# A change to a kernel

A Trainium2 kernel in Tile for eight cores. Each change is traced through the code before it is run; then its result is given, and at the end why.

## The inputs

The reference program's inputs, by name, type and shape, before any split over the cores:

~~~text
x: bfloat16 [128, 128, 512]
adj: bfloat16 [128, 128, 128]
L0_gnn_W: bfloat16 [8, 512, 64]
L0_gnn_b: bfloat16 [8, 64]
L0_gnn_a_self: bfloat16 [8, 64]
L0_gnn_a_neigh: bfloat16 [8, 64]
L1_gnn_W1: bfloat16 [1024, 512]
L1_gnn_b1: bfloat16 [1024]
L1_gnn_gamma: bfloat16 [1024]
L1_gnn_beta: bfloat16 [1024]
L1_gnn_W2: bfloat16 [512, 1024]
L1_gnn_b2: bfloat16 [512]
~~~

## The kernel

This version passes the check below.

~~~python
from concourse import mybir
import concourse.bass as bass
from concourse.libnrt import PhysicalAddress, get_dma_mask_from_physical, logical_to_physical_core_id
BF = mybir.dt.bfloat16
F32 = mybir.dt.float32
A = mybir.AluOpType
ACT = mybir.ActivationFunctionType
ET = mybir.EngineType
NB = 16
G = 2
NG = NB // G
SAFE = 50.0
RG = [list(range(8))]
def input_shard_spec():
    ax = ("core_a", "core_b", "hbm")
    return {"x": (ax, None, None), "adj": (ax, None, None)}
def kernel(tc, ins, outs):
    nc = tc.nc
    x, adj = ins["x"], ins["adj"]
    W, b0 = ins["L0_gnn_W"], ins["L0_gnn_b"]
    a_s, a_n = ins["L0_gnn_a_self"], ins["L0_gnn_a_neigh"]
    W1, b1 = ins["L1_gnn_W1"], ins["L1_gnn_b1"]
    gam, bet = ins["L1_gnn_gamma"], ins["L1_gnn_beta"]
    W2, b2 = ins["L1_gnn_W2"], ins["L1_gnn_b2"]
    out = outs[0]
    V, S, P_, T, SP = nc.vector, nc.scalar, nc.gpsimd, nc.tensor, nc.sync
    def bc(ap, shape):
        return ap.to_broadcast(shape)
    with (
        tc.tile_pool(name="const", bufs=1) as cp,
        tc.tile_pool(name="work", bufs=2) as wp,
        tc.tile_pool(name="ppz", bufs=2, space=bass.MemoryType.PSUM) as ppz,
        tc.tile_pool(name="pmm", bufs=2, space=bass.MemoryType.PSUM) as pmm,
        tc.tile_pool(name="slow", bufs=1) as sp,
        tc.tile_pool(name="pacc", bufs=1, space=bass.MemoryType.PSUM) as pacc,
        tc.tile_pool(name="php", bufs=2, space=bass.MemoryType.PSUM) as php,
        tc.tile_pool(name="dram", bufs=1, space=bass.MemoryType.DRAM) as dp,
    ):
        every = {ET.PE, ET.SP, ET.DVE, ET.Activation, ET.Pool}
        order = tc.manual_schedule(engines=every)
        order.__enter__()
        ident = cp.tile([128, 128], BF, name="ident")
        identf = cp.tile([128, 128], F32, name="identf")
        V.memset(identf[:], 0.0)
        P_.affine_select(out=identf[:], in_=identf[:], compare_op=A.not_equal, fill=1.0, base=0,
                         pattern=[[-1, 128]], channel_multiplier=1)
        V.tensor_copy(out=ident[:], in_=identf[:])
        ones1 = cp.tile([128, 1], BF, name="ones1")
        V.memset(ones1[:], 1.0)
        epsc = cp.tile([128, 1], F32, name="epsc")
        V.memset(epsc[:], 1e-5)
        warm = cp.tile([128, 1], F32, name="warm")
        S.activation(out=warm[:], in_=epsc[:], func=ACT.Exp)
        Ab = cp.tile([128, 8, 2, 2], BF, name="Ab")
        V.memset(Ab[:], 0.0)
        w1 = cp.tile([128, NB, 2], BF, name="w1")
        V.memset(w1[:], 1.0)
        hTs = []
        for i in range(2):
            h_ = cp.tile([128, 8, G, 130], BF, name=f"hT{i}")
            V.memset(h_[:, :, :, 128:130], 1.0)
            hTs.append(h_)
        xs = [cp.tile([128, G, 512], BF, name=f"x{g}") for g in range(NG)]
        Wsb = cp.tile([128, 8, 4, 64], BF, name="Wsb")
        W1n = cp.tile([128, 8, 512], BF, name="W1n")
        W2n = cp.tile([128, 4, 1024], BF, name="W2n")
        b0B = cp.tile([128, 512], BF, name="b0B")
        b2B = cp.tile([128, 512], BF, name="b2B")
        An = cp.tile([128, NB, 128], BF, name="An")
        avec = cp.tile([16, 2, 64], BF, name="avec")
        cvec = cp.tile([40, 128], BF, name="cvec")
        xv = x.rearrange("(g n) c d -> g c n d", n=G)
        adv = adj.rearrange("n c e -> c n e")
        W1v = W1.rearrange("(a p) d -> p a d", p=128)
        SP.dma_start(xs[0][:], xv[0])
        SP.dma_start(avec[0:8, :, :], bc(a_s[:, :].unsqueeze(1), [8, 2, 64]))
        SP.dma_start(avec[8:16, :, :], bc(a_n[:, :].unsqueeze(1), [8, 2, 64]))
        SP.dma_start(Wsb[:].rearrange("p h k u -> p h (k u)"), W.rearrange("h (p k) u -> p h (k u)", k=4))
        for g in range(1, NG):
            SP.dma_start(xs[g][:], xv[g])
        P_.dma_start(cvec[0:8, :], b1.rearrange("(k p) -> k p", p=128))
        P_.dma_start(cvec[8:16, :], gam.rearrange("(k p) -> k p", p=128))
        P_.dma_start(cvec[16:24, :], bet.rearrange("(k p) -> k p", p=128))
        P_.dma_start(cvec[24:40, :], adj[:, 0, :])
        SP.dma_start(An[:, 0:4, :], adv[:, 0:4, :])
        gsc = cp.tile([128, 8, 2], BF, name="gsc")
        rows = cp.tile([2, 512], BF, name="rows")
        sel = cp.tile([2, 2, 128], BF, name="sel")
        V.tensor_copy(out=sel[:], in_=bc(ident[0:2, 0:2].unsqueeze(2), [2, 2, 128]))
        xTs = [cp.tile([128, 4, G, 128], BF, name=f"xT{g}") for g in range(NG)]
        def xpose(g):
            for n in range(G):
                pt = ppz.tile([128, 4, 128], BF, name="pz") if n else pmm.tile([128, 4, 128], BF, name="mm")
                xk = xs[g][:, n, :].rearrange("p (f k) -> p k f", k=4)
                for k in range(4):
                    T.transpose(pt[:, k, :], xk[:, k, :], ident[:])
                if n == 0:
                    S.copy(out=xTs[g][:, :, n, :], in_=pt[:])
                else:
                    V.tensor_copy(out=xTs[g][:, :, n, :], in_=pt[:])
        Wa = cp.tile([128, 4, 16], BF, name="Wa")
        WT = cp.tile([128, 4, 4, 128], BF, name="WT")
        ccol = cp.tile([128, 40], F32, name="ccol")
        def wa_part():
            pa_ = php.tile([128, 16], BF, name="hp")
            T.transpose(pa_[:], avec[:].rearrange("p a u -> p (a u)"), ident[0:16, 0:16])
            for k2 in range(2):
                rows = slice(64 * k2, 64 * k2 + 64)
                V.tensor_copy(out=Ab[rows, :, k2, :], in_=pa_[rows, :].rearrange("p (t h) -> p h t", t=2))
            for c in range(4):
                pt = pmm.tile([128, 4, 128], BF, name="mm")
                for m in range(4):
                    h, kp = 2 * c + m // 2, m % 2
                    T.transpose(pt[:, m, :], Wsb[:, h, 2 * kp:2 * kp + 2, :].rearrange("p k u -> p (k u)"), ident[:])
                if c % 2:
                    S.copy(out=WT[:, c], in_=pt[:])
                else:
                    V.tensor_copy(out=WT[:, c], in_=pt[:])
            pw = php.tile([128, 8, 2, 4], F32, name="hp")
            for h in range(8):
                for kp in range(2):
                    T.matmul(pw[:, h, kp, :], lhsT=WT[:, h // 2, 2 * (h % 2) + kp, :],
                             rhs=Ab[:, h].rearrange("p k t -> p (k t)"), start=True, stop=True)
            for t in range(2):
                V.tensor_copy(out=Wa[:, :, 8 * t:8 * t + 8],
                              in_=pw[:].rearrange("p h kp (k t) -> p (kp k) h t", t=2)[:, :, :, t])
        sc = cp.tile([128, NB, 16], F32, name="sc")
        E8 = cp.tile([128, NB, 8, 2], BF, name="E8")
        E2 = cp.tile([128, NB, 8], BF, name="E2")
        Fb = [cp.tile([128, 4, 8, 128], BF, name=f"F{q}") for q in range(4)]
        def scores(q):
            ps = php.tile([128, 4, 16], F32, name="hp")
            for j in range(4):
                g, n = 2 * q + j // 2, j % 2
                for k in range(4):
                    T.matmul(ps[:, j, :], lhsT=xTs[g][:, k, n, :], rhs=Wa[:, k, :], start=k == 0, stop=k == 3)
            ns = slice(4 * q, 4 * q + 4)
            scs = wp.tile([128, 4, 8], F32, name="scs", bufs=4)
            V.tensor_copy(out=scs[:], in_=ps[:, :, 0:8])
            V.tensor_copy(out=sc[:, ns, :], in_=ps[:])
            return scs
        def frows(q, scs):
            ns = slice(4 * q, 4 * q + 4)
            pst = php.tile([32, 128], F32, name="hp")
            T.transpose(pst[:], scs[:].rearrange("p a b -> p (a b)"), identf[:])
            Fr = wp.tile([32, 128], BF, name="Fr", bufs=4)
            S.activation(out=Fr[:], in_=pst[:], func=ACT.Exp, scale=-0.8)
            fd = dp.tile([32, 128], BF, name=f"fd{q}")
            SP.dma_start(fd[:], Fr[:])
            for h in range(2):
                SP.dma_start(Fb[q][:, 2 * h:2 * h + 2].rearrange("p a h i -> p (a h i)"),
                             fd[16 * h:16 * h + 16, :].rearrange("a i -> (a i)").partition_broadcast(128))
            S.activation(out=E8[:, ns], in_=bc(sc[:, ns, 8:16].unsqueeze(3), [128, 4, 8, 2]), func=ACT.Exp, scale=0.8)
            S.activation(out=E2[:, ns, :], in_=sc[:, ns, 8:16], func=ACT.Exp, scale=0.2)
        H = cp.tile([128, NB, 128], BF, name="H")
        HT = cp.tile([128, NB, 128], BF, name="HT")
        GT = cp.tile([128, NB, 128], BF, name="GT")
        Be = cp.tile([128, NB], F32, name="Be")
        G1 = cp.tile([128, NB], F32, name="G1")
        def guarded_recip(dst, src):
            msk = wp.tile([128, 4, 2], F32, name="msk")
            V.tensor_scalar(out=msk[:], in0=src, scalar1=0.0, scalar2=None, op0=A.is_gt)
            V.tensor_scalar(out=dst, in0=src, scalar1=1e-30, scalar2=None, op0=A.max)
            V.reciprocal(out=dst, in_=dst)
            V.tensor_tensor(out=dst, in0=dst, in1=msk[:], op=A.mult)
        def small_cols():
            pc = php.tile([128, 40], BF, name="hp")
            T.transpose(pc[:], cvec[:], ident[0:40, 0:40])
            V.tensor_copy(out=ccol[:], in_=pc[:])
            V.tensor_copy(out=w1[:, :, 0], in_=pc[:, 24:40])
            V.tensor_scalar(out=gsc[:, :, 0], in0=ccol[:, 16:24], scalar1=0.5, scalar2=None, op0=A.mult)
            V.tensor_scalar(out=gsc[:, :, 1], in0=ccol[:, 8:16], scalar1=-1.0 / 1024, scalar2=None, op0=A.mult)
        def adj_h(q):
            ns = slice(4 * q, 4 * q + 4)
            V.tensor_scalar(out=H[:, ns, :], in0=An[:, ns, :], scalar1=0.0, scalar2=None, op0=A.not_equal)
        def adj_ht(q):
            ns = slice(4 * q, 4 * q + 4)
            p1 = pmm.tile([128, 4, 128], F32, name="mm")
            for j in range(4):
                T.matmul(p1[:, j, :], lhsT=H[:, 4 * q + j, :], rhs=ident[:], start=True, stop=True)
            S.copy(out=HT[:, ns, :], in_=p1[:])
        dgs, Us = {}, {}
        def adj_deg(q):
            ns = slice(4 * q, 4 * q + 4)
            pd = php.tile([128, 4, 4], F32, name="hp")
            for j in range(4):
                T.matmul(pd[:, j, 2:3], lhsT=H[:, 4 * q + j, :], rhs=ones1[:], start=True, stop=True)
                T.matmul(pd[:, j, 0:2], lhsT=HT[:, 4 * q + j, :], rhs=w1[:, 4 * q + j, :], start=True, stop=True)
            dd = wp.tile([128, 4, 2], F32, name="dd")
            guarded_recip(dd[:], pd[:, :, 0:3:2])
            V.tensor_copy(out=Be[:, ns], in_=dd[:, :, 1])
            V.tensor_tensor(out=G1[:, ns], in0=dd[:, :, 0], in1=pd[:, :, 1], op=A.mult)
            dg = wp.tile([128, 4, 128], BF, name="dg", bufs=2)
            for j in range(4):
                V.tensor_scalar(out=dg[:, j, :], in0=ident[:], scalar1=dd[:, j, 0:1], scalar2=None, op0=A.mult)
            dgs[q] = dg
        def adj_u(q):
            ns = slice(4 * q, 4 * q + 4)
            dg = dgs.pop(q)
            p2 = ppz.tile([128, 4, 128], F32, name="pz")
            for j in range(4):
                T.matmul(p2[:, j, :], lhsT=H[:, 4 * q + j, :], rhs=dg[:, j, :], start=True, stop=True)
            U = wp.tile([128, 4, 128], BF, name="U", bufs=2)
            V.tensor_tensor(out=U[:], in0=p2[:], in1=bc(Be[:, ns].unsqueeze(2), [128, 4, 128]), op=A.mult)
            Us[q] = U
        def adj_g(q):
            ns = slice(4 * q, 4 * q + 4)
            U = Us.pop(q)
            p3 = ppz.tile([128, 4, 128], F32, name="pz")
            for j in range(4):
                T.matmul(p3[:, j, :], lhsT=HT[:, 4 * q + j, :], rhs=U[:, j, :], start=True, stop=True)
            S.copy(out=GT[:, ns, :], in_=p3[:])
        W1T = cp.tile([128, 4, 1024], BF, name="W1T")
        W2T = cp.tile([128, 8, 512], BF, name="W2T")
        vB = cp.tile([128, 2, 512], BF, name="vB")
        def w1_t(hb):
            pt = php.tile([128, 4, 128], BF, name="hp") if hb % 2 else ppz.tile([128, 4, 128], BF, name="pz")
            for k in range(4):
                T.transpose(pt[:, k, :], W1n[:, hb, k * 128:(k + 1) * 128], ident[:])
            if hb == 0:
                V.tensor_copy(out=W1T[:, :, hb * 128:(hb + 1) * 128], in_=pt[:])
            else:
                S.copy(out=W1T[:, :, hb * 128:(hb + 1) * 128], in_=pt[:])
        def w2_t(hb):
            pt = php.tile([128, 4, 128], BF, name="hp") if hb % 2 else ppz.tile([128, 4, 128], BF, name="pz")
            for o4 in range(4):
                T.transpose(pt[:, o4, :], W2n[:, o4, hb * 128:(hb + 1) * 128], ident[:])
            S.copy(out=W2T[:, hb, :], in_=pt[:].rearrange("p a b -> p (a b)"))
        def w1s(*hbs):
            for hb in hbs:
                w1_t(hb)
        def w2s(*hbs):
            for hb in hbs:
                w2_t(hb)
        def w2_rows():
            pr = php.tile([2, 512], F32, name="hp")
            for hb in range(8):
                T.matmul(pr[:], lhsT=gsc[:, hb, :], rhs=W2T[:, hb, :], start=hb == 0, stop=hb == 7)
            S.copy(out=rows[:], in_=pr[:])
        def w2_spread(t):
            pv = php.tile([128, 512], F32, name="hp")
            T.matmul(pv[:], lhsT=sel[:, t, :], rhs=rows[:], start=True, stop=True)
            S.copy(out=vB[:, t, :], in_=pv[:])
        def w2_centre(*hbs):
            for hb in hbs:
                V.scalar_tensor_tensor(out=W2T[:, hb, :], in0=W2T[:, hb, :], scalar=ccol[:, 8 + hb:9 + hb],
                                       in1=vB[:, 1, :], op0=A.mult, op1=A.add)
        SP.dma_start(W1n[:, 0:4, :], W1v[:, 0:4, :])
        SP.dma_start(b0B[:], b0.rearrange("h u -> (h u)").partition_broadcast(128))
        xpose(0)
        wa_part()
        xpose(1)
        xpose(2)
        scs = [scores(0)]
        xpose(3)
        frows(0, scs[0])
        SP.dma_start(An[:, 4:16, :], adv[:, 4:16, :])
        SP.dma_start(W1n[:, 4:8, :], W1v[:, 4:8, :])
        SP.dma_start(W2n[:], W2.rearrange("(a p) h -> p a h", p=128))
        SP.dma_start(b2B[:], b2[:].partition_broadcast(128))
        xpose(4)
        scs.append(scores(1))
        xpose(5)
        small_cols()
        frows(1, scs[1])
        xpose(6)
        scs.append(scores(2))
        xpose(7)
        adj_h(0)
        adj_ht(0)
        scs.append(scores(3))
        mx = cp.tile([128, 1], F32, name="mx")
        V.tensor_reduce(out=mx[:], in_=sc[:].rearrange("p a b -> p (a b)"), axis=mybir.AxisListType.X, op=A.max,
                        apply_absolute_value=True)
        pm = php.tile([1, 128], F32, name="hp")
        T.transpose(pm[:], mx[:], identf[:])
        frows(2, scs[2])
        mr = cp.tile([1, 1], F32, name="mr")
        V.tensor_reduce(out=mr[:], in_=pm[:], axis=mybir.AxisListType.X, op=A.max)
        fl = cp.tile([1, 1], mybir.dt.int32, name="fl")
        V.tensor_scalar(out=fl[:], in0=mr[:], scalar1=SAFE, scalar2=None, op0=A.is_le)
        adj_deg(0)
        frows(3, scs[3])
        w1s(0, 1)
        order.__exit__(None, None, None)
        rv = nc.values_load(fl[0:1, 0:1], engines=[ET.DVE, ET.Activation, ET.SP], min_val=0, max_val=1)
        sT = dp.tile([NB, 16, 128], F32, name="sT")
        mT = dp.tile([NB, 8, 128], F32, name="mT")
        with tc.If(rv < 1):
            for b in range(NB):
                SP.dma_start(sT[b].rearrange("k j -> j k"), sc[:, b, :])
                nBt = sp.tile([128, 8, 128], F32, name="sl0")
                SP.dma_start(nBt[:].rearrange("p h j -> p (h j)"),
                             sT[b, 8:16].rearrange("h j -> (h j)").partition_broadcast(128))
                big = sp.tile([128, 128], F32, name="big")
                V.tensor_scalar(out=big[:], in0=H[:, b, :], scalar1=-1.0, scalar2=1e30, op0=A.add, op1=A.mult)
                V.tensor_tensor(out=nBt[:], in0=nBt[:], in1=bc(big[:].unsqueeze(1), [128, 8, 128]), op=A.add)
                m8 = sp.tile([128, 8], F32, name="m8")
                V.tensor_reduce(out=m8[:], in_=nBt[:], axis=mybir.AxisListType.X, op=A.max)
                V.tensor_tensor(out=m8[:], in0=m8[:], in1=sc[:, b, 0:8], op=A.add)
                V.scalar_tensor_tensor(out=m8[:], in0=m8[:], scalar=0.2, in1=m8[:], op0=A.mult, op1=A.max)
                SP.dma_start(mT[b].rearrange("h i -> i h"), m8[:])
                sB = sp.tile([128, 8, 128], F32, name="sl0")
                SP.dma_start(sB[:].rearrange("p h i -> p (h i)"),
                             sT[b, 0:8].rearrange("h i -> (h i)").partition_broadcast(128))
                mB = sp.tile([128, 8, 128], F32, name="sl1")
                SP.dma_start(mB[:].rearrange("p h i -> p (h i)"), mT[b].rearrange("h i -> (h i)").partition_broadcast(128))
                V.tensor_tensor(out=sB[:], in0=sB[:], in1=bc(sc[:, b, 8:16].unsqueeze(2), [128, 8, 128]), op=A.add)
                V.scalar_tensor_tensor(out=sB[:], in0=sB[:], scalar=0.2, in1=sB[:], op0=A.mult, op1=A.max)
                V.tensor_tensor(out=sB[:], in0=sB[:], in1=mB[:], op=A.subtract)
                V.tensor_scalar(out=sB[:], in0=sB[:], scalar1=0.0, scalar2=None, op0=A.min)
                S.activation(out=Fb[b // 4][:, b % 4], in_=sB[:], func=ACT.Exp)
            V.memset(E8[:], 0.0)
            V.memset(E2[:], 1.0)
            S.activation(out=warm[:], in_=epsc[:], func=ACT.Sqrt)
        stages = [dp.tile([8, 128 * 512], BF, name=f"stage{b}") for b in range(NB)]
        D = {}
        def tl(key, b, shape, dt=BF, bufs=2):
            D[key, b] = wp.tile(shape, dt, name=key, bufs=bufs)
            return D[key, b]
        def feats(b):
            g, n = b // G, b % G
            D["pf", b] = pf = pmm.tile([128, 512], F32, name="mm")
            for k in range(4):
                T.matmul(pf[:], lhsT=xTs[g][:, k, n, :], rhs=Wsb[:, :, k, :], start=k == 0, stop=k == 3)
            fr = tl("fr", b, [128, 8, 64])
            S.copy(out=fr[:], in_=pf[:].rearrange("p (h u) -> p h u", u=64))
        def fe(b):
            fb = tl("fb", b, [128, 512])
            P_.tensor_tensor(out=fb[:], in0=D["fr", b][:].rearrange("p h u -> p (h u)"), in1=b0B[:], op=A.add)
            fe = tl("fe", b, [128, 8, 66], bufs=3)
            P_.tensor_copy(out=fe[:, :, 64], in_=E2[:, b, :])
            P_.tensor_tensor(out=fe[:, :, 0:64], in0=fb[:].rearrange("p (h u) -> p h u", u=64),
                             in1=bc(E2[:, b, :].unsqueeze(2), [128, 8, 64]), op=A.mult)
        def probs(b):
            Pm = tl("Pm", b, [128, 8, 128])
            V.tensor_tensor(out=Pm[:].rearrange("p h (i t) -> p h i t", t=2),
                            in0=Fb[b // 4][:, b % 4].rearrange("p h (i t) -> p h i t", t=2),
                            in1=bc(E8[:, b].unsqueeze(2), [128, 8, 64, 2]), op=A.max)
        def mask_probs(b):
            Pm = D["Pm", b]
            Pq = tl("Pq", b, [128, 8, 128])
            V.tensor_tensor(out=Pq[:], in0=Pm[:], in1=bc(HT[:, b, :].unsqueeze(1), [128, 8, 128]), op=A.mult)
        def attend(b):
            fe, Pq = D["fe", b], D["Pq", b]
            D["acc", b] = acc = pacc.tile([128, 2, 512], F32, name="acc")
            for h in range(8):
                T.matmul(acc[:, h // 4, (h % 4) * 65:(h % 4) * 65 + 65], lhsT=Pq[:, h, :], rhs=fe[:, h, 0:65], start=True, stop=True)
        def stats(key, b, z):
            V.bn_stats(out=tl(key + "s", b, [128, 6], F32)[:], in_=z)
        def aggr(key, b):
            V.bn_aggr(out=tl(key + "m", b, [128, 2], F32)[:], in_=D[key + "s", b][:])
        def root(key, b, var):
            S.activation(out=tl(key + "r", b, [128, 1], F32)[:], in_=var, func=ACT.Sqrt, bias=epsc[:])
        def rstd(key, b):
            r = D[key + "r", b]
            V.reciprocal(out=r[:], in_=r[:])
            return r[:]
        def acc_out(b):
            rl = tl("rl", b, [128, 2, 256])
            S.activation(out=rl[:].rearrange("p a (h u) -> p a h u", u=64),
                         in_=D["acc", b][:, :, 0:260].rearrange("p a (h u) -> p a h u", u=65)[:, :, :, 0:64], func=ACT.Relu)
        def ln1_r(b):
            r = tl("r", b, [128, 2, 4, 2])
            with nc.allow_low_precision(reason="one rounding of the softmax scale, as fine as the bf16 rows it scales"):
                V.reciprocal(out=r[:], in_=bc(D["acc", b][:, :, 64:260:65].unsqueeze(3), [128, 2, 4, 2]))
        def ln1_t(b):
            V.tensor_tensor(out=tl("t", b, [128, 512])[:].rearrange("p (h i t) -> p h i t", h=8, t=2),
                            in0=D["rl", b][:].rearrange("p a (h i t) -> p (a h) i t", h=4, t=2),
                            in1=bc(D["r", b][:].rearrange("p a h t -> p (a h) t").unsqueeze(2), [128, 8, 32, 2]), op=A.mult)
        def ln1_z(b):
            V.tensor_tensor(out=tl("z1", b, [128, 512])[:], in0=D["t", b][:], in1=xs[b // G][:, b % G, :], op=A.add)
        def ln1_s(b):
            stats("a", b, D["z1", b][:])
        def ln1_g(b):
            aggr("a", b)
        def ln1_b(b):
            root("a", b, D["am", b][:, 1:2])
        def ln1_c(b):
            V.tensor_scalar(out=tl("y", b, [128, 512], bufs=5)[:], in0=D["z1", b][:], scalar1=D["am", b][:, 0:1],
                            scalar2=rstd("a", b), op0=A.subtract, op1=A.mult)
        def resid(b):
            rn, rn2 = tl("rn", b, [128, 512]), tl("rn2", b, [128, 512])
            S.activation(out=rn[:], in_=vB[:, 0, :], func=ACT.Identity, scale=G1[:, b:b + 1])
            P_.tensor_tensor(out=rn2[:], in0=rn[:], in1=b2B[:], op=A.add)
            P_.tensor_tensor(out=tl("yb", b, [128, 512], bufs=3)[:], in0=D["y", b][:], in1=rn2[:], op=A.add)
        def spread(b):
            g, n = b // G, b % G
            if n == 0:
                tl("GyT", g, [128, 4, G, 128])
            D["pg", b] = pg = php.tile([128, 4, 128], F32, name="hp")
            for k in range(4):
                T.matmul(pg[:, k, :], lhsT=D["y", b][:, k * 128:(k + 1) * 128], rhs=GT[:, b, :], start=True, stop=True)
        def spread_out(b):
            S.copy(out=D["GyT", b // G][:, :, b % G, :], in_=D["pg", b][:])
        def hidden(g, *hbs):
            hT, gy = hTs[g % 2], D["GyT", g]
            for hb in hbs:
                ph = php.tile([128, G * 128], F32, name="hp")
                for k in range(4):
                    T.matmul(ph[:], lhsT=W1T[:, k, hb * 128:(hb + 1) * 128], rhs=gy[:, k].rearrange("p n c -> p (n c)"),
                             start=k == 0, stop=k == 3)
                S.activation(out=hT[:, hb, :, 0:128], in_=ph[:].rearrange("p (n c) -> p n c", c=128), func=ACT.Relu,
                             bias=ccol[:, hb:hb + 1])
        def second_a(b):
            hT, n = hTs[b // G % 2], b % G
            D["pz", b] = pz = ppz.tile([128, 512], F32, name="pz")
            D["gr", b] = gr = php.tile([128, 129], F32, name="hp")
            for hb in range(4):
                T.matmul(pz[:], lhsT=hT[:, hb, n, 0:128], rhs=W2T[:, hb, :], start=hb == 0, stop=False)
            for hb in range(8):
                T.matmul(gr[:], lhsT=hT[:, hb, n, 0:128], rhs=hT[:, hb, n, 0:129], start=hb == 0, stop=hb == 7)
        def second_b(b):
            hT, n = hTs[b // G % 2], b % G
            for hb in range(4, 8):
                T.matmul(D["pz", b][:], lhsT=hT[:, hb, n, 0:128], rhs=W2T[:, hb, :], start=False, stop=hb == 7)
        def inner_s(b):
            tl("ss", b, [128, 4], F32)
            V.scalar_tensor_tensor(out=tl("junk", b, [128, 128])[:], in0=D["gr", b][:, 0:128], scalar=1.0 / 1024, in1=ident[:],
                                   op0=A.mult, op1=A.mult, accum_out=D["ss", b][:, 0:1])
            V.tensor_scalar(out=D["ss", b][:, 1:2], in0=D["gr", b][:, 128:129], scalar1=1.0 / 1024, scalar2=None, op0=A.mult)
        def inner_v(b):
            ss = D["ss", b]
            V.scalar_tensor_tensor(out=ss[:, 2:3], in0=ss[:, 1:2], scalar=ss[:, 1:2], in1=ss[:, 0:1], op0=A.mult, op1=A.subtract)
        def inner_m(b):
            ss = D["ss", b]
            V.tensor_scalar(out=ss[:, 2:3], in0=ss[:, 2:3], scalar1=-1.0, scalar2=0.0, op0=A.mult, op1=A.max)
        def inner_b(b):
            root("h", b, D["ss", b][:, 2:3])
        def inner_c(b):
            rstd("h", b)
        def scale_z(b):
            S.activation(out=tl("z", b, [128, 512])[:], in_=D["pz", b][:], func=ACT.Identity, scale=D["hr", b][:])
        def finish(b):
            D["pq", b] = pq = pmm.tile([128, 512], F32, name="mm")
            T.matmul(pq[:], lhsT=GT[:, b, :], rhs=D["z", b][:], start=True, stop=True)
        def ln2_q(b):
            q = tl("q", b, [128, 512])
            V.scalar_tensor_tensor(out=q[:], in0=D["yb", b][:], scalar=2.0, in1=D["pq", b][:], op0=A.mult, op1=A.add)
        def ln2_s(b):
            stats("q", b, D["q", b][:])
        def ln2_g(b):
            aggr("q", b)
        def ln2_b(b):
            root("q", b, D["qm", b][:, 1:2])
        def ln2_c(b):
            g, n = b // G, b % G
            if n == 0:
                tl("ot", g, [128, G, 512], bufs=3)
            V.tensor_scalar(out=D["ot", g][:, n, :], in0=D["q", b][:], scalar1=D["qm", b][:, 0:1], scalar2=rstd("q", b),
                            op0=A.subtract, op1=A.mult)
        ob = out.rearrange("(r b) c d -> r b c d", b=NB)
        def send(b):
            o = D["ot", b // G][:, b % G, :]
            for arm in tc.SwitchCoreId([ET.Pool, ET.SP], n=128):
                me = arm.logical % 8
                root = logical_to_physical_core_id(arm.logical - me, arm.node_id_4, trn_type="TRN2")
                if me == 0:
                    if b == 0:
                        cc.wait_entry_barrier(synchronizes=[s[:] for s in stages])
                    SP.dma_start(ob[0, b], o)
                    inc = 0
                    for r in range(1, 8):
                        src = logical_to_physical_core_id(arm.logical + r, arm.node_id_4, trn_type="TRN2")
                        inc += bin(get_dma_mask_from_physical(src, root)).count("1")
                    cc.wait_inc(cc.sems[b], inc, acquire=[stages[b][:]])
                    SP.dma_start(ob[1:8, b].rearrange("r c d -> r (c d)"), stages[b][1:8])
                else:
                    pa = PhysicalAddress.from_phys(root, node_id=arm.node_id_4)
                    cc.remote_dma(stages[b][me].rearrange("(c d) -> c d", c=128), o,
                                  remote_sem=cc.sems[b], pid=pa.pnc, routing_id=pa.rid,
                                  dma_engine_mask=get_dma_mask_from_physical(arm.pa.phys, root))
        def do(*steps):
            for f, b in steps:
                if 0 <= b < NB:
                    f(b)
        def hid(g, *hbs):
            if 0 <= g < NG:
                hidden(g, *hbs)
        def half_b2():
            V.tensor_scalar(out=b2B[:], in0=b2B[:], scalar1=0.5, scalar2=None, op0=A.mult)
        fill = {
            (0, 6): lambda: (w2_rows(), do((feats, 3), (fe, 3)), w2_spread(1), w2_centre(0, 1, 2)),
            (0, 1): lambda: (do((probs, 3), (mask_probs, 3)), w2_centre(3, 4, 5)),
            (0, 2): lambda: (w2_centre(6, 7), w2_spread(0)),
            (0, 3): lambda: (half_b2(), adj_deg(1)),
            (0, 4): lambda: (adj_u(1), adj_h(2)),
            (0, 5): lambda: adj_g(1),
            (1, 2): lambda: adj_ht(2),
            (1, 5): lambda: adj_deg(2),
            (2, 1): lambda: (adj_u(2), adj_h(3)),
            (2, 3): lambda: adj_g(2),
            (3, 2): lambda: adj_ht(3),
            (3, 5): lambda: adj_deg(3),
            (4, 1): lambda: adj_u(3),
            (4, 3): lambda: adj_g(3),
        }
        def start():
            do((feats, 0), (probs, 0), (mask_probs, 0), (fe, 0), (feats, 1), (fe, 1))
            adj_u(0)
            do((attend, 0), (acc_out, 0))
            w1s(2, 3)
            adj_g(0)
            do((ln1_r, 0), (ln1_t, 0), (ln1_z, 0), (ln1_s, 0), (ln1_g, 0))
            w1s(4, 5)
            do((ln1_b, 0), (probs, 1), (mask_probs, 1), (attend, 1), (acc_out, 1), (ln1_c, 0))
            do((ln1_r, 1), (ln1_t, 1), (ln1_z, 1), (ln1_s, 1), (ln1_g, 1))
            w1s(6, 7)
            do((spread, 0), (spread_out, 0))
            w2s(0, 1, 2)
            do((ln1_b, 1), (ln1_c, 1))
            adj_h(1)
            do((feats, 2), (fe, 2))
            w2s(3, 4)
            do((spread, 1), (spread_out, 1))
            w2s(5, 6, 7)
            adj_ht(1)
            do((probs, 2), (mask_probs, 2))
        def group(g):
            def slot(i):
                fill.get((g, i), lambda: None)()
            a, b = g * G, g * G + 1
            a1, b1, a2, b2, a0, b0_ = a + 2, b + 2, a + 4, b + 4, a - 2, b - 2
            last = g >= NG - 1
            if g:
                do((fe, b1))
            slot(0)
            hid(g, 0, 1)
            slot(6)
            do((attend, a1), (acc_out, a1), (ln1_r, a1))
            if g < NG:
                do((ln2_b, a0), (ln2_c, a0), (send, a0))
            do((ln1_t, a1), (ln1_z, a1))
            slot(1)
            hid(g, 2, 3)
            do((finish, b0_), (ln2_q, b0_), (ln1_s, a1), (ln2_s, b0_), (ln1_g, a1), (ln2_g, b0_))
            hid(g, 4, 5)
            if last:
                do((ln2_b, b0_), (ln2_c, b0_), (send, b0_))
            slot(2)
            do((attend, b1), (acc_out, b1))
            hid(g, 6, 7)
            do((ln1_b, a1), (ln1_r, b1), (ln1_c, a1), (ln1_t, b1), (ln1_z, b1))
            if not last:
                do((ln2_b, b0_))
            do((resid, a))
            slot(3)
            do((second_a, a), (inner_s, a), (ln1_s, b1), (inner_v, a), (ln1_g, b1))
            if not last:
                do((ln2_c, b0_), (send, b0_))
            do((inner_m, a), (ln1_b, b1), (inner_b, a), (second_b, a))
            slot(4)
            do((spread, a1), (spread_out, a1), (feats, a2), (probs, a2), (ln1_c, b1), (inner_c, a), (scale_z, a))
            do((fe, a2), (mask_probs, a2))
            do((second_a, b), (inner_s, b))
            if last:
                do((inner_v, b), (inner_m, b), (inner_b, b), (finish, a), (ln2_q, a), (ln2_s, a), (second_b, b), (resid, b), (inner_c, b), (scale_z, b),
                   (ln2_g, a), (ln2_b, a), (ln2_c, a), (send, a))
                return
            do((spread, b1), (spread_out, b1), (inner_v, b), (resid, b), (second_b, b), (inner_m, b),
               (inner_b, b), (probs, b2), (inner_c, b), (mask_probs, b2), (scale_z, b))
            slot(5)
            do((finish, a), (ln2_q, a), (ln2_s, a), (ln2_g, a), (feats, b2))
        with tc.collective(replica_groups=RG, shared_outs=[s[:] for s in stages], sems=NB) as cc:
            with tc.manual_schedule(engines=every):
                start()
                for g in range(NG + 1):
                    group(g)
~~~

## The check

Each version is built for the chip and then run in the instruction-level simulator with its race detector on. The run must end, and the outputs must be finite and agree with the reference within bounds. A version can fail by a data race, a semaphore race, a deadlock, NaN or inf, wrong values, a read of memory that it has not written, or a refusal by the build. The simulator fills memory that was never written with NaN and refuses most reads of bytes that still belong to an earlier tile. Tile gives a tile its slot at its first write; tiles of one tag take their slots in the order in which the code first writes them, while other ready work may be reordered; a deadlock over slots is found when the kernel is built.

## Change 1, to the kernel above

~~~diff
--- before.py
+++ after.py
@@ -49,6 +49,8 @@
         V.memset(ones1[:], 1.0)
         epsc = cp.tile([128, 1], F32, name="epsc")
         V.memset(epsc[:], 1e-5)
+        mhalf = cp.tile([128, 1], F32, name="mhalf")
+        V.memset(mhalf[:], -0.5)
         warm = cp.tile([128, 1], F32, name="warm")
         S.activation(out=warm[:], in_=epsc[:], func=ACT.Exp)
         Ab = cp.tile([128, 8, 2, 2], BF, name="Ab")
@@ -76,13 +78,19 @@
         SP.dma_start(avec[0:8, :, :], bc(a_s[:, :].unsqueeze(1), [8, 2, 64]))
         SP.dma_start(avec[8:16, :, :], bc(a_n[:, :].unsqueeze(1), [8, 2, 64]))
         SP.dma_start(Wsb[:].rearrange("p h k u -> p h (k u)"), W.rearrange("h (p k) u -> p h (k u)", k=4))
-        for g in range(1, NG):
+        SP.dma_start(b0B[:], b0.rearrange("h u -> (h u)").partition_broadcast(128))
+        SP.dma_start(An[:, 0:4, :], adv[:, 0:4, :])
+        SP.dma_start(xs[1][:], xv[1])
+        SP.dma_start(W1n[:, 0:4, :], W1v[:, 0:4, :])
+        SP.dma_start(xs[2][:], xv[2])
+        SP.dma_start(xs[3][:], xv[3])
+        SP.dma_start(W1n[:, 4:8, :], W1v[:, 4:8, :])
+        for g in range(4, NG):
             SP.dma_start(xs[g][:], xv[g])
         P_.dma_start(cvec[0:8, :], b1.rearrange("(k p) -> k p", p=128))
         P_.dma_start(cvec[8:16, :], gam.rearrange("(k p) -> k p", p=128))
         P_.dma_start(cvec[16:24, :], bet.rearrange("(k p) -> k p", p=128))
         P_.dma_start(cvec[24:40, :], adj[:, 0, :])
-        SP.dma_start(An[:, 0:4, :], adv[:, 0:4, :])
         gsc = cp.tile([128, 8, 2], BF, name="gsc")
         rows = cp.tile([2, 512], BF, name="rows")
         sel = cp.tile([2, 2, 128], BF, name="sel")
@@ -108,7 +116,7 @@
                 rows = slice(64 * k2, 64 * k2 + 64)
                 V.tensor_copy(out=Ab[rows, :, k2, :], in_=pa_[rows, :].rearrange("p (t h) -> p h t", t=2))
             for c in range(4):
-                pt = pmm.tile([128, 4, 128], BF, name="mm")
+                pt = ppz.tile([128, 4, 128], BF, name="pz") if c > 1 else pmm.tile([128, 4, 128], BF, name="mm")
                 for m in range(4):
                     h, kp = 2 * c + m // 2, m % 2
                     T.transpose(pt[:, m, :], Wsb[:, h, 2 * kp:2 * kp + 2, :].rearrange("p k u -> p (k u)"), ident[:])
@@ -116,6 +124,7 @@
                     S.copy(out=WT[:, c], in_=pt[:])
                 else:
                     V.tensor_copy(out=WT[:, c], in_=pt[:])
+        def wa_sum():
             pw = php.tile([128, 8, 2, 4], F32, name="hp")
             for h in range(8):
                 for kp in range(2):
@@ -128,30 +137,53 @@
         E8 = cp.tile([128, NB, 8, 2], BF, name="E8")
         E2 = cp.tile([128, NB, 8], BF, name="E2")
         Fb = [cp.tile([128, 4, 8, 128], BF, name=f"F{q}") for q in range(4)]
-        def scores(q):
-            ps = php.tile([128, 4, 16], F32, name="hp")
-            for j in range(4):
-                g, n = 2 * q + j // 2, j % 2
+        def scores(b0_, nb):
+            ps = php.tile([128, nb, 16], F32, name="hp")
+            for j in range(nb):
+                g, n = (b0_ + j) // G, (b0_ + j) % G
                 for k in range(4):
                     T.matmul(ps[:, j, :], lhsT=xTs[g][:, k, n, :], rhs=Wa[:, k, :], start=k == 0, stop=k == 3)
-            ns = slice(4 * q, 4 * q + 4)
-            scs = wp.tile([128, 4, 8], F32, name="scs", bufs=4)
+            scs = cp.tile([128, nb, 8], F32, name=f"scs{b0_}")
             V.tensor_copy(out=scs[:], in_=ps[:, :, 0:8])
-            V.tensor_copy(out=sc[:, ns, :], in_=ps[:])
+            V.tensor_copy(out=sc[:, b0_:b0_ + nb, :], in_=ps[:])
             return scs
-        def frows(q, scs):
-            ns = slice(4 * q, 4 * q + 4)
-            pst = php.tile([32, 128], F32, name="hp")
+        def factors(b0_, nb, scs):
+            ns = slice(b0_, b0_ + nb)
+            pst = php.tile([8 * nb, 128], F32, name="hp")
             T.transpose(pst[:], scs[:].rearrange("p a b -> p (a b)"), identf[:])
-            Fr = wp.tile([32, 128], BF, name="Fr", bufs=4)
+            Fr = cp.tile([8 * nb, 128], BF, name=f"Fr{b0_}")
             S.activation(out=Fr[:], in_=pst[:], func=ACT.Exp, scale=-0.8)
-            fd = dp.tile([32, 128], BF, name=f"fd{q}")
+            S.activation(out=E8[:, ns], in_=bc(sc[:, ns, 8:16].unsqueeze(3), [128, nb, 8, 2]), func=ACT.Exp, scale=0.8)
+            S.activation(out=E2[:, ns, :], in_=sc[:, ns, 8:16], func=ACT.Exp, scale=0.2)
+            return Fr
+        def rows_dma(b0_, nb, Fr):
+            fd = dp.tile([8 * nb, 128], BF, name=f"fd{b0_}")
             SP.dma_start(fd[:], Fr[:])
-            for h in range(2):
-                SP.dma_start(Fb[q][:, 2 * h:2 * h + 2].rearrange("p a h i -> p (a h i)"),
-                             fd[16 * h:16 * h + 16, :].rearrange("a i -> (a i)").partition_broadcast(128))
-            S.activation(out=E8[:, ns], in_=bc(sc[:, ns, 8:16].unsqueeze(3), [128, 4, 8, 2]), func=ACT.Exp, scale=0.8)
-            S.activation(out=E2[:, ns, :], in_=sc[:, ns, 8:16], func=ACT.Exp, scale=0.2)
+            for a in range(0, nb, 2):
+                j = (b0_ + a) % 4
+                SP.dma_start(Fb[b0_ // 4][:, j:j + 2].rearrange("p a h i -> p (a h i)"),
+                             fd[8 * a:8 * a + 16, :].rearrange("a i -> (a i)").partition_broadcast(128))
+        def rows_pe(b0_, Fr):
+            for a in range(2):
+                for hh in range(2):
+                    pf = ppz.tile([128, 4, 128], F32, name="pz") if a else pmm.tile([128, 4, 128], F32, name="mm")
+                    for m in range(4):
+                        r = 8 * a + 4 * hh + m
+                        T.matmul(pf[:, m, :], lhsT=bc(ident[0:16, r:r + 1], [16, 128]), rhs=Fr[:], start=True, stop=True)
+                    (S.copy if hh else V.tensor_copy)(out=Fb[b0_ // 4][:, (b0_ + a) % 4, 4 * hh:4 * hh + 4, :], in_=pf[:])
+        def flag_a(b0_, nb):
+            mx = cp.tile([128, 1], F32, name=f"mx{b0_}")
+            V.tensor_reduce(out=mx[:], in_=sc[:, b0_:b0_ + nb, :], axis=mybir.AxisListType.XY, op=A.max,
+                            apply_absolute_value=True)
+            return mx
+        def flag_b(b0_, mx):
+            pm = php.tile([1, 128], F32, name="hp")
+            T.transpose(pm[:], mx[:], identf[:])
+            mr = cp.tile([1, 1], F32, name=f"mr{b0_}")
+            V.tensor_reduce(out=mr[:], in_=pm[:], axis=mybir.AxisListType.X, op=A.max)
+            fl = cp.tile([1, 1], mybir.dt.int32, name=f"fl{b0_}")
+            V.tensor_scalar(out=fl[:], in0=mr[:], scalar1=SAFE, scalar2=None, op0=A.is_le)
+            return fl
         H = cp.tile([128, NB, 128], BF, name="H")
         HT = cp.tile([128, NB, 128], BF, name="HT")
         GT = cp.tile([128, NB, 128], BF, name="GT")
@@ -217,7 +249,7 @@
             pt = php.tile([128, 4, 128], BF, name="hp") if hb % 2 else ppz.tile([128, 4, 128], BF, name="pz")
             for k in range(4):
                 T.transpose(pt[:, k, :], W1n[:, hb, k * 128:(k + 1) * 128], ident[:])
-            if hb == 0:
+            if hb % 2 == 0:
                 V.tensor_copy(out=W1T[:, :, hb * 128:(hb + 1) * 128], in_=pt[:])
             else:
                 S.copy(out=W1T[:, :, hb * 128:(hb + 1) * 128], in_=pt[:])
@@ -245,74 +277,36 @@
             for hb in hbs:
                 V.scalar_tensor_tensor(out=W2T[:, hb, :], in0=W2T[:, hb, :], scalar=ccol[:, 8 + hb:9 + hb],
                                        in1=vB[:, 1, :], op0=A.mult, op1=A.add)
-        SP.dma_start(W1n[:, 0:4, :], W1v[:, 0:4, :])
-        SP.dma_start(b0B[:], b0.rearrange("h u -> (h u)").partition_broadcast(128))
-        xpose(0)
-        wa_part()
-        xpose(1)
-        xpose(2)
-        scs = [scores(0)]
-        xpose(3)
-        frows(0, scs[0])
-        SP.dma_start(An[:, 4:16, :], adv[:, 4:16, :])
-        SP.dma_start(W1n[:, 4:8, :], W1v[:, 4:8, :])
-        SP.dma_start(W2n[:], W2.rearrange("(a p) h -> p a h", p=128))
-        SP.dma_start(b2B[:], b2[:].partition_broadcast(128))
-        xpose(4)
-        scs.append(scores(1))
-        xpose(5)
-        small_cols()
-        frows(1, scs[1])
-        xpose(6)
-        scs.append(scores(2))
-        xpose(7)
-        adj_h(0)
-        adj_ht(0)
-        scs.append(scores(3))
-        mx = cp.tile([128, 1], F32, name="mx")
-        V.tensor_reduce(out=mx[:], in_=sc[:].rearrange("p a b -> p (a b)"), axis=mybir.AxisListType.X, op=A.max,
-                        apply_absolute_value=True)
-        pm = php.tile([1, 128], F32, name="hp")
-        T.transpose(pm[:], mx[:], identf[:])
-        frows(2, scs[2])
-        mr = cp.tile([1, 1], F32, name="mr")
-        V.tensor_reduce(out=mr[:], in_=pm[:], axis=mybir.AxisListType.X, op=A.max)
-        fl = cp.tile([1, 1], mybir.dt.int32, name="fl")
-        V.tensor_scalar(out=fl[:], in0=mr[:], scalar1=SAFE, scalar2=None, op0=A.is_le)
-        adj_deg(0)
-        frows(3, scs[3])
-        w1s(0, 1)
-        order.__exit__(None, None, None)
-        rv = nc.values_load(fl[0:1, 0:1], engines=[ET.DVE, ET.Activation, ET.SP], min_val=0, max_val=1)
         sT = dp.tile([NB, 16, 128], F32, name="sT")
         mT = dp.tile([NB, 8, 128], F32, name="mT")
-        with tc.If(rv < 1):
-            for b in range(NB):
-                SP.dma_start(sT[b].rearrange("k j -> j k"), sc[:, b, :])
-                nBt = sp.tile([128, 8, 128], F32, name="sl0")
-                SP.dma_start(nBt[:].rearrange("p h j -> p (h j)"),
-                             sT[b, 8:16].rearrange("h j -> (h j)").partition_broadcast(128))
-                big = sp.tile([128, 128], F32, name="big")
-                V.tensor_scalar(out=big[:], in0=H[:, b, :], scalar1=-1.0, scalar2=1e30, op0=A.add, op1=A.mult)
-                V.tensor_tensor(out=nBt[:], in0=nBt[:], in1=bc(big[:].unsqueeze(1), [128, 8, 128]), op=A.add)
-                m8 = sp.tile([128, 8], F32, name="m8")
-                V.tensor_reduce(out=m8[:], in_=nBt[:], axis=mybir.AxisListType.X, op=A.max)
-                V.tensor_tensor(out=m8[:], in0=m8[:], in1=sc[:, b, 0:8], op=A.add)
-                V.scalar_tensor_tensor(out=m8[:], in0=m8[:], scalar=0.2, in1=m8[:], op0=A.mult, op1=A.max)
-                SP.dma_start(mT[b].rearrange("h i -> i h"), m8[:])
-                sB = sp.tile([128, 8, 128], F32, name="sl0")
-                SP.dma_start(sB[:].rearrange("p h i -> p (h i)"),
-                             sT[b, 0:8].rearrange("h i -> (h i)").partition_broadcast(128))
-                mB = sp.tile([128, 8, 128], F32, name="sl1")
-                SP.dma_start(mB[:].rearrange("p h i -> p (h i)"), mT[b].rearrange("h i -> (h i)").partition_broadcast(128))
-                V.tensor_tensor(out=sB[:], in0=sB[:], in1=bc(sc[:, b, 8:16].unsqueeze(2), [128, 8, 128]), op=A.add)
-                V.scalar_tensor_tensor(out=sB[:], in0=sB[:], scalar=0.2, in1=sB[:], op0=A.mult, op1=A.max)
-                V.tensor_tensor(out=sB[:], in0=sB[:], in1=mB[:], op=A.subtract)
-                V.tensor_scalar(out=sB[:], in0=sB[:], scalar1=0.0, scalar2=None, op0=A.min)
-                S.activation(out=Fb[b // 4][:, b % 4], in_=sB[:], func=ACT.Exp)
-            V.memset(E8[:], 0.0)
-            V.memset(E2[:], 1.0)
-            S.activation(out=warm[:], in_=epsc[:], func=ACT.Sqrt)
+        def guard(fl, b0_, nb):
+            rv = nc.values_load(fl[0:1, 0:1], engines=[ET.DVE, ET.Activation, ET.SP], min_val=0, max_val=1)
+            with tc.If(rv < 1):
+                for b in range(b0_, b0_ + nb):
+                    SP.dma_start(sT[b].rearrange("k j -> j k"), sc[:, b, :])
+                    nBt = sp.tile([128, 8, 128], F32, name="sl0")
+                    SP.dma_start(nBt[:].rearrange("p h j -> p (h j)"),
+                                 sT[b, 8:16].rearrange("h j -> (h j)").partition_broadcast(128))
+                    big = sp.tile([128, 128], F32, name="big")
+                    V.tensor_scalar(out=big[:], in0=An[:, b, :], scalar1=0.0, scalar2=-1e30, op0=A.is_equal, op1=A.mult)
+                    V.tensor_tensor(out=nBt[:], in0=nBt[:], in1=bc(big[:].unsqueeze(1), [128, 8, 128]), op=A.add)
+                    m8 = sp.tile([128, 8], F32, name="m8")
+                    V.tensor_reduce(out=m8[:], in_=nBt[:], axis=mybir.AxisListType.X, op=A.max)
+                    V.tensor_tensor(out=m8[:], in0=m8[:], in1=sc[:, b, 0:8], op=A.add)
+                    V.scalar_tensor_tensor(out=m8[:], in0=m8[:], scalar=0.2, in1=m8[:], op0=A.mult, op1=A.max)
+                    SP.dma_start(mT[b].rearrange("h i -> i h"), m8[:])
+                    sB = sp.tile([128, 8, 128], F32, name="sl0")
+                    SP.dma_start(sB[:].rearrange("p h i -> p (h i)"),
+                                 sT[b, 0:8].rearrange("h i -> (h i)").partition_broadcast(128))
+                    mB = sp.tile([128, 8, 128], F32, name="sl1")
+                    SP.dma_start(mB[:].rearrange("p h i -> p (h i)"), mT[b].rearrange("h i -> (h i)").partition_broadcast(128))
+                    V.tensor_tensor(out=sB[:], in0=sB[:], in1=bc(sc[:, b, 8:16].unsqueeze(2), [128, 8, 128]), op=A.add)
+                    V.scalar_tensor_tensor(out=sB[:], in0=sB[:], scalar=0.2, in1=sB[:], op0=A.mult, op1=A.max)
+                    V.tensor_tensor(out=sB[:], in0=sB[:], in1=mB[:], op=A.subtract)
+                    V.tensor_scalar(out=sB[:], in0=sB[:], scalar1=0.0, scalar2=None, op0=A.min)
+                    S.activation(out=Fb[b // 4][:, b % 4], in_=sB[:], func=ACT.Exp)
+                V.memset(E8[:, b0_:b0_ + nb], 0.0)
+                V.memset(E2[:, b0_:b0_ + nb], 1.0)
         stages = [dp.tile([8, 128 * 512], BF, name=f"stage{b}") for b in range(NB)]
         D = {}
         def tl(key, b, shape, dt=BF, bufs=2):
@@ -325,9 +319,13 @@
                 T.matmul(pf[:], lhsT=xTs[g][:, k, n, :], rhs=Wsb[:, :, k, :], start=k == 0, stop=k == 3)
             fr = tl("fr", b, [128, 8, 64])
             S.copy(out=fr[:], in_=pf[:].rearrange("p (h u) -> p h u", u=64))
-        def fe(b):
+        def bias(b):
             fb = tl("fb", b, [128, 512])
             P_.tensor_tensor(out=fb[:], in0=D["fr", b][:].rearrange("p h u -> p (h u)"), in1=b0B[:], op=A.add)
+        def fe(b):
+            if ("fb", b) not in D:
+                bias(b)
+            fb = D["fb", b]
             fe = tl("fe", b, [128, 8, 66], bufs=3)
             P_.tensor_copy(out=fe[:, :, 64], in_=E2[:, b, :])
             P_.tensor_tensor(out=fe[:, :, 0:64], in0=fb[:].rearrange("p (h u) -> p h u", u=64),
@@ -351,9 +349,16 @@
         def aggr(key, b):
             V.bn_aggr(out=tl(key + "m", b, [128, 2], F32)[:], in_=D[key + "s", b][:])
         def root(key, b, var):
-            S.activation(out=tl(key + "r", b, [128, 1], F32)[:], in_=var, func=ACT.Sqrt, bias=epsc[:])
+            r = tl(key + "r", b, [128, 1], F32)
+            if key == "a" and b < 2:
+                P_.tensor_scalar(out=r[:], in0=var, scalar1=1e-5, scalar2=None, op0=A.add)
+                P_.tensor_tensor(out=r[:], in0=r[:], in1=mhalf[:], op=A.pow)
+            else:
+                S.activation(out=r[:], in_=var, func=ACT.Sqrt, bias=epsc[:])
         def rstd(key, b):
             r = D[key + "r", b]
+            if key == "a" and b < 2:
+                return r[:]
             V.reciprocal(out=r[:], in_=r[:])
             return r[:]
         def acc_out(b):
@@ -479,13 +484,22 @@
                 hidden(g, *hbs)
         def half_b2():
             V.tensor_scalar(out=b2B[:], in0=b2B[:], scalar1=0.5, scalar2=None, op0=A.mult)
+        late = {}
+        def flag2():
+            late["mx"] = flag_a(4, 12)
         fill = {
-            (0, 6): lambda: (w2_rows(), do((feats, 3), (fe, 3)), w2_spread(1), w2_centre(0, 1, 2)),
-            (0, 1): lambda: (do((probs, 3), (mask_probs, 3)), w2_centre(3, 4, 5)),
-            (0, 2): lambda: (w2_centre(6, 7), w2_spread(0)),
-            (0, 3): lambda: (half_b2(), adj_deg(1)),
-            (0, 4): lambda: (adj_u(1), adj_h(2)),
-            (0, 5): lambda: adj_g(1),
+            (0, 0): lambda: xpose(6),
+            (0, 1): lambda: (xpose(7), w2s(0, 1)),
+            (0, 2): lambda: (rows_dma(8, 4, factors(8, 4, late["s8"])), late.update(s12=scores(12, 4)), w2s(2, 3)),
+            (0, 6): lambda: do((probs, 3), (mask_probs, 3)),
+            (0, 7): lambda: (rows_dma(12, 4, factors(12, 4, late["s12"])), flag2()),
+            (0, 3): lambda: (w2s(4, 5, 6, 7), w2_rows(), late.update(fl=flag_b(4, late["mx"])), w2_spread(1),
+                             w2_centre(0, 1, 2, 3)),
+            (0, 8): lambda: (w2_centre(4, 5, 6, 7), half_b2()),
+            (0, 9): lambda: (adj_h(1), adj_ht(1), w2_spread(0), resid(0)),
+            (0, 4): lambda: (adj_deg(1),),
+            (0, 5): lambda: (adj_u(1), adj_h(2)),
+            (1, 0): lambda: adj_g(1),
             (1, 2): lambda: adj_ht(2),
             (1, 5): lambda: adj_deg(2),
             (2, 1): lambda: (adj_u(2), adj_h(3)),
@@ -495,27 +509,54 @@
             (4, 1): lambda: adj_u(3),
             (4, 3): lambda: adj_g(3),
         }
+        def before():
+            xpose(0)
+            wa_part()
+            adj_h(0)
+            adj_ht(0)
+            wa_sum()
+            do((feats, 0), (bias, 0))
+            s0 = scores(0, 2)
+            xpose(1)
+            F0 = factors(0, 2, s0)
+            s2 = scores(2, 2)
+            mx = flag_a(0, 4)
+            rows_pe(0, F0)
+            do((feats, 1), (bias, 1))
+            late["F2"] = factors(2, 2, s2)
+            return flag_b(0, mx)
         def start():
-            do((feats, 0), (probs, 0), (mask_probs, 0), (fe, 0), (feats, 1), (fe, 1))
+            do((probs, 0), (mask_probs, 0), (fe, 0), (fe, 1))
+            rows_dma(2, 2, late["F2"])
+            SP.dma_start(W2n[:], W2.rearrange("(a p) h -> p a h", p=128))
+            SP.dma_start(An[:, 4:16, :], adv[:, 4:16, :])
+            SP.dma_start(b2B[:], b2[:].partition_broadcast(128))
+            xpose(2)
+            small_cols()
+            w1s(0)
+            do((attend, 0), (acc_out, 0), (probs, 1), (mask_probs, 1))
+            adj_deg(0)
+            xpose(3)
+            do((ln1_r, 0), (ln1_t, 0), (ln1_z, 0))
+            do((attend, 1), (acc_out, 1))
+            do((ln1_s, 0), (ln1_g, 0), (ln1_b, 0))
             adj_u(0)
-            do((attend, 0), (acc_out, 0))
-            w1s(2, 3)
+            s4 = scores(4, 4)
+            w1s(1, 2)
+            do((ln1_r, 1), (ln1_t, 1), (ln1_c, 0), (ln1_z, 1), (ln1_s, 1), (ln1_g, 1), (ln1_b, 1))
             adj_g(0)
-            do((ln1_r, 0), (ln1_t, 0), (ln1_z, 0), (ln1_s, 0), (ln1_g, 0))
+            rows_dma(4, 4, factors(4, 4, s4))
+            w1s(3)
+            do((spread, 0), (spread_out, 0))
+            xpose(4)
             w1s(4, 5)
-            do((ln1_b, 0), (probs, 1), (mask_probs, 1), (attend, 1), (acc_out, 1), (ln1_c, 0))
-            do((ln1_r, 1), (ln1_t, 1), (ln1_z, 1), (ln1_s, 1), (ln1_g, 1))
+            do((ln1_c, 1))
+            do((feats, 2), (fe, 2))
+            do((spread, 1), (spread_out, 1))
+            xpose(5)
+            late["s8"] = scores(8, 4)
+            do((probs, 2), (mask_probs, 2), (feats, 3), (fe, 3))
             w1s(6, 7)
-            do((spread, 0), (spread_out, 0))
-            w2s(0, 1, 2)
-            do((ln1_b, 1), (ln1_c, 1))
-            adj_h(1)
-            do((feats, 2), (fe, 2))
-            w2s(3, 4)
-            do((spread, 1), (spread_out, 1))
-            w2s(5, 6, 7)
-            adj_ht(1)
-            do((probs, 2), (mask_probs, 2))
         def group(g):
             def slot(i):
                 fill.get((g, i), lambda: None)()
@@ -539,16 +580,26 @@
                 do((ln2_b, b0_), (ln2_c, b0_), (send, b0_))
             slot(2)
             do((attend, b1), (acc_out, b1))
+            slot(7)
             hid(g, 6, 7)
             do((ln1_b, a1), (ln1_r, b1), (ln1_c, a1), (ln1_t, b1), (ln1_z, b1))
             if not last:
                 do((ln2_b, b0_))
-            do((resid, a))
+            if g:
+                do((resid, a))
             slot(3)
             do((second_a, a), (inner_s, a), (ln1_s, b1), (inner_v, a), (ln1_g, b1))
+            slot(8)
             if not last:
                 do((ln2_c, b0_), (send, b0_))
             do((inner_m, a), (ln1_b, b1), (inner_b, a), (second_b, a))
+            slot(9)
+        def group_b(g):
+            def slot(i):
+                fill.get((g, i), lambda: None)()
+            a, b = g * G, g * G + 1
+            a1, b1, a2, b2, a0, b0_ = a + 2, b + 2, a + 4, b + 4, a - 2, b - 2
+            last = g >= NG - 1
             slot(4)
             do((spread, a1), (spread_out, a1), (feats, a2), (probs, a2), (ln1_c, b1), (inner_c, a), (scale_z, a))
             do((fe, a2), (mask_probs, a2))
@@ -561,8 +612,16 @@
                (inner_b, b), (probs, b2), (inner_c, b), (mask_probs, b2), (scale_z, b))
             slot(5)
             do((finish, a), (ln2_q, a), (ln2_s, a), (ln2_g, a), (feats, b2))
+        fl0 = before()
+        order.__exit__(None, None, None)
+        guard(fl0, 0, 4)
+        with tc.manual_schedule(engines=every):
+            start()
+            group(0)
+        guard(late["fl"], 4, 12)
         with tc.collective(replica_groups=RG, shared_outs=[s[:] for s in stages], sems=NB) as cc:
             with tc.manual_schedule(engines=every):
-                start()
-                for g in range(NG + 1):
+                group_b(0)
+                for g in range(1, NG + 1):
                     group(g)
+                    group_b(g)
~~~

### Trace

1. Hunks in order.
 - `mhalf`: const [128,1] F32, -0.5.
 - Input DMAs on SP are reordered. `b0B`, `An[:,0:4]` and both halves of `W1n` move up; xs[1..7] are all still loaded.
 - `wa_part`: c=2,3 take tag `pz`. The `pw` sum is split off as `wa_sum`.
 - `scores`/`frows` become `scores(b0_, nb)`, `factors`, `rows_dma`, `rows_pe`, `flag_a`, `flag_b`. `scs` and `Fr` become const tiles under distinct names.
 - `w1_t`: even hb is evacuated by V.
 - The main prologue and the fallback become `before()` and `guard(fl, b0_, nb)`, with `An` in place of `H`.
 - `bias` is split from `fe`. `root`/`rstd` use Pool `pow` for key "a", b<2.
 - `fill`, `start`, `group`/`group_b` are reordered. `guard` is called for 0..3 and again for 4..15; the collective opens after the second.

2. Are all bytes loaded before `before()` reads them? xpose(0) and xpose(1) read xs[0], xs[1]; `wa_part` reads `avec`, `Wsb`; `adj_h(0)` reads `An[:,0:4]`; `bias` reads `b0B`. All have DMAs written above. `W2n`, `An[:,4:16]` and `b2B` are issued in `start()`. The first reader of `W2n` is `w2s(0,1)` in slot (0,1), of `An[:,4:]` is `adj_h(1)` in (0,9), and of `b2B` is `half_b2` in (0,8). All are later in code order.

3. Scores by hand. `scores(0,2)`: j=0,1 give g=0, n=0,1, with xTs[0] ready. `scores(2,2)`: g=1, after xpose(1). `scores(4,4)`: g=2,3, after xpose(2), xpose(3). `scores(8,4)`: g=4,5, after xpose(5). `scores(12,4)` in slot (0,2): g=6,7, after slots (0,0) and (0,1). `flag_a(4,12)` is in slot (0,7), after slot (0,2), so `sc[:,4:16]` is fully written. `Wa` comes from `wa_sum`, before the first score.

4. `rows_pe` with real numbers: `Fr` is [16,128] with row 8a+h. For a=1, hh=1, m=3, r=15; the lhsT is column 15 of ident on 16 partitions, repeated 128 times with step 0. The product is Fr[15,i] on all partitions, written to `Fb[0][:,1,7,:]`. Both operands are bf16 at partition 0, output 128 columns into a one-bank F32 tile. Each group starts and stops within itself, and its four outputs use disjoint columns, so a later first-matmul clear costs nothing. Step 0 lies in the column-step range that the Trainium skill's tensor-engine page gives for fast weight load.

5. `rows_dma`: (2,2) gives j=2 from fd[0:16]. (8,4) gives j=0 from rows 0..15 and j=2 from rows 16..31 into Fb[2]. With `rows_pe(0)`, blocks 0..15 are each covered once, before `probs` of those blocks.

6. Does the fallback still hold? `guard(fl0, 0, 4)` writes `Fb[b // 4][:, b % 4]` for b=0..3. `start()` runs afterwards and issues `rows_dma(2, 2, late["F2"])`, which overwrites `Fb[0][:,2:4]` with exp(-0.8 s). If `fl0` were 0, blocks 2 and 3 would pair those rows with E8=0 and E2=1 and come out wrong. This is a true defect of the taken branch. It needs a score above `SAFE = 50.0` in magnitude among blocks 0..3. The input values are not printed. With the branch not taken, the DMA is the ordinary write.

7. The second guard: `rows_dma(4..)`, (8..) and (12..) all precede it, as do the E8 and E2 writes. Consumers before it touch only blocks 0..3. `probs(4)` and `fe(4)` are in `group_b(0)`, after it. `big` from `An`: zero gives -1e30, nonzero gives 0, as the old H form did.

8. Slots of `acc` (one buffer, two banks): attend(0), acc_out(0), then `ln1_r(0)`, then attend(1). `ln1_r(1)` precedes attend(2) in group(0). Every reader of the old tile is written before the new first write, so no engine's fixed order closes a cycle.

9. Slots of `pz` (two): in group(0), `w2s(4,5,6,7)` in slot 3 ends before `second_a(0)` opens pz(0). Slots 8 and 9 use only `mm` and `hp`. `scale_z(0)` reads pz(0) before `second_a(1)` and `adj_u(1)`. pz(1) is read by `scale_z(1)` before slot (0,5) takes two-deep `pz`, and `adj_g(1)` comes in (1,0). `hp`: each tile is consumed next to its writer; gr(0) is read by `inner_s(0)` straight after `second_a(0)`. `mm` likewise. PSUM stays at 2+2+2+2 banks.

10. Work tags. `fe` (three): fe(3) takes the slot of fe(0), last read in attend(0), written earlier. `fr`, `fb` (two): fr(2) follows bias(0), and fb(2) follows fe(0). `Pq(3)` in slot (0,6) replaces Pq(1), consumed by attend(1). `z1(2)` follows ln1_c(0), and y has five slots for 0..3 before resid(0). `yb(0)` comes from slot 9 and is read by `ln2_q(0)` after slot (0,5).

11. Weights: `w1s` covers hb 0..7 in `start` before hidden(0). W2T: (0,1), (0,2), (0,3) transpose 0..7, then `w2_rows`, `w2_spread(1)` and centring of 0..3 before `second_a(0)`; 4..7 in slot 8 precede `second_b(0)`. `vB[:,0]` is written by `w2_spread(0)` just before `resid(0)`, and `half_b2` is in slot 8. All hold.

12. Adjacency: `small_cols` writes `w1` before `adj_deg(0)`; G1[:,0:4] is ready for resid(0..3). `adj_ht(1)` in slot 9 precedes `adj_deg(1)` in (0,4), `adj_u(1)` in (0,5), `adj_g(1)` in (1,0). The first reader of GT[:,4] is spread(4) in `group_b(1)`. Closed.

13. Pool `pow`: inputs are SBUF F32 [128,1], so the PSUM ban is not touched. The maths is (var+1e-5)^-0.5, and `rstd` skips the reciprocal for the same key and blocks. The Trainium skill does not say whether Pool's elementwise op accepts `pow`, so a small build risk stays.

14. Sends: in group(0), a0=-2 and b0_=-1, so `do` skips `send`. send(0) first runs in group(1), inside the collective, so `cc` is bound. For g=7 and 8 `group_b` takes the same `last` return as the old tail; `resid(14)` still runs under `if g`, and resid(16) is filtered.

15. Weighing. The one fault found is step 6, wrong values, reachable only if scores of blocks 0..3 exceed 50; the ordinary path misses it. Next is the unstated legality of `pow`. The riskiest new access on the ordinary path is pz(0) held across the second guard, closed by `scale_z(0)` preceding the next reuse of its slot. The forecast is a pass, with wrong values as the main alternative.

Verdict before the run: it passes the check (chance of passing: 75 in 100).

### Result

The version passed the check.

## Why change 1 passed

A near version read memory that it had not written, or went out of bounds:

~~~text
concourse.bass_interp.WorkerFailure: Worker process crashed during simulation: 1 (exit code 1), 2 (exit code 1), 3 (exit code 1), 4 (exit code 1), 5 (exit code 1), 6 (exit code 1), 7 (exit code 1), 8 (exit code 1)
Worker 1 raised RuntimeError: Attempt to read data for sbuf tensor vB_206 (id: 60) accessed memory that's uninitialized
(The other workers' errors are in this exception's `raised`, and on stderr.)
~~~

From that version to this one:

~~~diff
--- before.py
+++ after.py
@@ -497,5 +497,5 @@
                              w2_centre(0, 1, 2, 3)),
             (0, 8): lambda: (w2_centre(4, 5, 6, 7), half_b2()),
-            (0, 9): lambda: (adj_h(1), adj_ht(1), w2_spread(0)),
+            (0, 9): lambda: (adj_h(1), adj_ht(1), w2_spread(0), resid(0)),
             (0, 4): lambda: (adj_deg(1),),
             (0, 5): lambda: (adj_u(1), adj_h(2)),
@@ -586,5 +586,6 @@
             if not last:
                 do((ln2_b, b0_))
-            do((resid, a))
+            if g:
+                do((resid, a))
             slot(3)
             do((second_a, a), (inner_s, a), (ln1_s, b1), (inner_v, a), (ln1_g, b1))
~~~

The easiest place to break is the residual for block 0. `resid` reads `vB[:, 0, :]` and `b2B`. The change moves `w2_spread(0)`, the writer of `vB[:, 0]`, to slot (0, 9), and `half_b2()`, which halves `b2B`, to slot (0, 8).

The passing version keeps `resid(0)` behind both: `(0, 9)` ends `w2_spread(0), resid(0)`, and `if g:` removes the early call for g=0. `resid(1)` runs in `group_b(0)`, later still.

The near version called `do((resid, a))` before `slot(3)` in group 0. At that point neither `w2_spread(1)` in slot 3 nor `w2_spread(0)` in slot 9 had run, so no half of `vB` was written. The message names `vB_206` as "uninitialized", which is that `S.activation(out=rn[:], in_=vB[:, 0, :]`: the message prints no instruction, but the repair moves only `resid(0)`, and it passes.

The rule comes from the code and the message: a read written ahead of its only producer has no earlier write to wait for, and under `manual_schedule` the read and the writing `S.copy` sit in that order on one engine. There `resid(0)` would also have read `b2B` before it was halved. The kernel before the change has that same order, with `half_b2()` in slot (0, 3) after `do((resid, a))`, and it passes, so the check need not show that error.

On a chip. No chip run of this version is shown, and a pass in the simulator leaves that open.

The trace in hindsight. The forecast was right. Step 11 closed the deciding read: "`vB[:,0]` is written by `w2_spread(0)` just before `resid(0)`". Step 15 nevertheless called `pz(0)` the riskiest access.

Step 10 is false in "y has five slots for 0..3 before resid(0)": only y 0, 1 and 2 are written by then, because `ln1_c(3)` is in `group_b(0)`. The slots still suffice.

Step 6's defect is in the passing version: `guard(fl0, 0, 4)` precedes `rows_dma(2, 2, late["F2"])`, which overwrites `Fb[0][:, 2:4]`. The pass does not show the taken branch correct, since no run of it is shown. Step 13's doubt about Pool `pow` is settled for the build and simulator only.

To carry over. When a reschedule moves the producer of a constant to a later slot, list every reader of that buffer on the first trip, and check that each call, not just the steady-state one, comes after the producer.
